# A change to a kernel

A Trainium2 kernel in Tile for eight cores. Each change is traced through the code before it is run; then its result is given, and at the end why.

## The inputs

From the reference program:

~~~python
kernel_name = 'mk_perceiver_d1_seqx_r2_ba9054'
~~~

The reference program's inputs, by name, type and shape, before any split over the cores:

~~~text
x: bfloat16 [64, 32, 512]
ctx_1024: bfloat16 [64, 257, 512]
mask_Bx1x1xS2_fk0: bfloat16 [64, 1, 1, 257]
L0_xattn_Wq: bfloat16 [512, 512]
L0_xattn_bq: bfloat16 [512]
L0_xattn_Wk: bfloat16 [512, 512]
L0_xattn_bk: bfloat16 [512]
L0_xattn_Wv: bfloat16 [512, 512]
L0_xattn_bv: bfloat16 [512]
L0_xattn_Wo: bfloat16 [512, 512]
L0_xattn_bo: bfloat16 [512]
L0_attn_in_proj_w: bfloat16 [512, 2048]
L0_attn_conv_w: bfloat16 [1024, 1, 4]
L0_attn_conv_b: bfloat16 [1024]
L0_attn_x_proj_w: bfloat16 [1024, 33]
L0_attn_dt_w: bfloat16 [1024]
L0_attn_dt_b: bfloat16 [1024]
L0_attn_A_log: bfloat16 [1024, 16]
L0_attn_D: bfloat16 [1024]
L0_attn_out_proj_w: bfloat16 [1024, 512]
L0_ffn_w1: bfloat16 [2048, 512]
L0_ffn_b1: bfloat16 [2048]
L0_ffn_w2: bfloat16 [512, 2048]
L0_ffn_b2: bfloat16 [512]
~~~

## The kernel

This version passes the check below. Parts that the changes do not touch are left out, as marked.

~~~python
import ml_dtypes
import numpy as np
import concourse.bass as bass
import concourse.tile as tile
from concourse import mybir
AF = mybir.ActivationFunctionType
OP = mybir.AluOpType
AX = mybir.AxisListType
BF = mybir.dt.bfloat16
F32 = mybir.dt.float32
PSUM = bass.MemoryType.PSUM
DRAM = bass.MemoryType.DRAM
R = 8
NB = 8
T = 32
D = 512
KEYS = 257
G = 4
E = 1024
N = 16
FT = 16
MAGIC = 12582912.0
# ... lines 23 to 33 left out
def _tables():
# ... lines 35 to 37 left out
    ident = np.eye(128)
# ... lines 39 to 43 left out
def kernel(tc, ins, outs):
    nc = tc.nc
    PE, V, S, P, SY = nc.tensor, nc.vector, nc.scalar, nc.gpsimd, nc.sync
# ... lines 47 to 52 left out
    dr = tc.tile_pool(name="dr", bufs=1, space=DRAM)
    with cst as c, dr as dp:
        ta = c.tile([128, 256], BF, name="ta")
        ident, bmask = ta[:, 0:128], ta[:, 128:256]
        identf = c.tile([128, 128], F32, name="identf")
        onesf = c.tile([128, 128], F32, name="onesf")
        onesb = c.tile([1, 128], BF, name="onesb")
        x_sb = c.tile([128, 2, D], BF, name="x_sb")
        x2 = c.tile([128, 2, D], F32, name="x2")
# ... lines 62 to 69 stand in the diff
        res = c.tile([128, 2, D], BF, name="res")
        resg0 = c.tile([128, R, D], BF, name="resg0")
        resg1 = c.tile([128, R, D], BF, name="resg1")
# ... lines 73 to 85 stand in the diff
        al = c.tile([128, 8, N], BF, name="al")
        V.memset(onesf[:], 1.0)
        V.memset(onesb[:], 1.0)
        V.memset(eps_t[:, 0:1], EPS_LN)
# ... lines 90 to 95 stand in the diff
            shared_outs=[wg[:], wsg[:], mxg[:], mxg2[:], resg0[:], resg1[:]],
            sems=5,
        ) as cc:
            sem_w, sem_m1, sem_m2, sem_r0, sem_r1 = cc.sems
            def layernorm(pool, src, stats, dst, ai):
                V.bn_stats(stats[:, 0:6], src)
                V.bn_aggr(stats[:, 6:8], stats[:, 0:6])
# ... lines 103 to 112 stand in the diff
                tc.tile_pool(name="as", bufs=2, space=PSUM) as p_s,
                tc.tile_pool(name="apv", bufs=1, space=PSUM) as p_pv,
            ):
                ctxl = at.tile([8, D], BF, name="ctxl")
                wmine = at.tile([128, 2048], BF, name="wmine")
                KTl = at.tile([128, G, NB], BF, name="KTl")
                ctxTl = at.tile([128, 4, NB], BF, name="ctxTl")
                wq = at.tile([128, 4, D], BF, name="wq", tag="e4")
                wk = at.tile([128, 4, D], BF, name="wk")
                wv = at.tile([128, 4, D], BF, name="wv")
                wo = at.tile([128, 4, D], BF, name="wo")
                bo = at.tile([1, D], BF, name="bo")
                bqkv = at.tile([12, 128], BF, name="bqkv")
                bT = at.tile([128, 12], F32, name="bT")
                Vl = at.tile([8, D], BF, name="Vl")
                Vlms = [at.tile([128, 2, G, 128], BF, name=f"Vlm{i}") for i in range(2)]
                Pls = [at.tile([128, 128], BF, name=f"Pl{i}") for i in range(2)]
                mk = at.tile([128, NB, KEYS], BF, name="mk")
                xn = at.tile([128, 2, D], BF, name="xn", tag="e2")
                xnT = at.tile([128, 4, 256], BF, name="xnT")
# ... lines 133 to 139 stand in the diff
                def load_ctx(b):
# ... lines 141 to 165 stand in the diff
                    SY.dma_start(out=dtb[:], in_=ins["L0_attn_dt_b"][:].partition_broadcast(128))
                    SY.dma_start(out=tb[:], in_=tab_b[:, :])
# ... lines 168 to 218 stand in the diff
                SY.dma_start(out=w2n[:], in_=ins["L0_ffn_w2"][:, :])
                def weights_quant():
                    V.tensor_reduce(ws[:, 0:2], w1n[:], AX.X, OP.max, apply_absolute_value=True)
                    V.tensor_reduce(ws[0:64, 2:3], w2n[:], AX.X, OP.max, apply_absolute_value=True)
# ... lines 223 to 228 stand in the diff
                        w1f = at.tile([128, D], F32, name="w1f", tag=f"wf2{j}")
                        P.tensor_scalar(w1f[:], w1n[:, j], ws[:, 6 + j:7 + j], MAGIC, OP.mult, OP.add)
                        P.tensor_scalar(w1i[:, j], w1f[:], -MAGIC, 1.0, OP.add, OP.mult)
                    p1 = p_mm.tile([128, 1024], BF, name="mm")
                    for j in range(2):
                        for k in range(4):
                            PE.transpose(p1[:, k * 256 + j * 128:k * 256 + j * 128 + 128],
                                         w1i[:, j, k * 128:(k + 1) * 128], ident)
                    V.tensor_scalar(wmine[:, 0:1024], p1[:], 127.0, -128.0, OP.min, OP.max)
                    w2i = at.tile([64, 2048], BF, name="w2i", tag="wi")
                    for j in range(4):
                        s = slice(512 * j, 512 * j + 512)
                        w2f = at.tile([64, 512], F32, name="w2f", tag=f"wf2{j % 2}")
                        P.tensor_scalar(w2f[:], w2n[:, s], ws[0:64, 8:9], MAGIC, OP.mult, OP.add)
                        P.tensor_scalar(w2i[:, s], w2f[:], -MAGIC, 1.0, OP.add, OP.mult)
                    p2 = p_mm.tile([128, 1024], BF, name="mm")
# ... lines 245 to 265 stand in the diff
                    for e in range(8):
                        PE.transpose(pt[:, e * 128:(e + 1) * 128], alr[:, e].rearrange("p b n -> p (b n)"), ident)
                    S.activation(Abc[:], pt[:], AF.Exp)
                ctxTs, KTs, VVs, st_b = {}, {}, {}, {}
                def ctx_t(b):
                    if b not in ctx:
                        load_ctx(b)
                    ctxTs[b] = aw.tile([128, 4, 256], BF, name="ctxT")
                    pc = p_tr.tile([128, 1024], BF, name="tr")
                    for k in range(4):
                        for j in range(2):
# ... lines 277 to 282 stand in the diff
                        pk = p_mm.tile([128, 512], F32, name="mm")
                        for g in (2 * gp, 2 * gp + 1):
                            for k in range(4):
                                PE.matmul(pk[:, (g % 2) * 256:(g % 2) * 256 + 256], wk[:, k, g * 128:(g + 1) * 128],
                                          ctxTs[b][:, k, :], start=(k == 0), stop=(k == 3))
                        for g in (2 * gp, 2 * gp + 1):
                            S.activation(KT[:, g, 0:256], pk[:, (g % 2) * 256:(g % 2) * 256 + 256],
                                         AF.Identity, bias=bT[:, 4 + g:5 + g])
                    P.tensor_copy(KT[:, :, 256], KTl[:, :, b])
                    if b % 2 == 0:
                        for g in range(G):
                            SY.dma_start(out=Vlms[b // 2 % 2][g:g + 1, :, g, :], in_=Vl[b:b + 2, g * 128:(g + 1) * 128])
                def v_proj(b):
                    VV = VVs[b] = aw.tile([128, 2, D], BF, name="VV")
                    for j in range(2):
                        pv = p_mm.tile([128, 512], F32, name="mm")
                        for k in range(4):
                            PE.matmul(pv[:], ctxTs[b][:, k, j * 128:(j + 1) * 128], wv[:, k, :],
                                      start=(k == 0), stop=(k == 3))
                        S.activation(VV[:, j, :], pv[:], AF.Copy)
                def scores(b, gs):
# ... lines 304 to 309 left out
                    mkf, Pb, sm, _ = st_b[b]
# ... lines 311 to 326 left out
                    pt0 = p_tp.tile([128, 1024], BF, name="tp")
# ... lines 328 to 338 left out
                def pv_out(b):
                    PT, PTl = st_b[b]
                    po = p_pv.tile([128, G, 128], F32, name="pv")
                    for g in range(G):
                        for k in range(2):
                            PE.matmul(po[:, g, :], VVs[b][:, k, g * 128:(g + 1) * 128], PT[:, k, g, :],
                                      start=(k == 0), stop=False)
                        PE.matmul(po[:, g, :], Vlms[b // 2 % 2][:, b % 2, g, :], PTl[:], start=False, stop=True)
                    for h in range(4):
                        s = slice(32 * h, 32 * h + 32)
                        V.tensor_tensor(OT[s].rearrange("p g (t b) -> p g t b", b=NB)[:, :, :, b],
                                        po[s, :, 32 * h:32 * h + 32],
# ... lines 351 to 359 stand in the diff
                        if b:
                            pv_out(b - 1)
                        scores(b, (2, 3))
# ... lines 363 to 378 stand in the diff
                    for g in range(G):
                        PE.matmul(pp[:], OT[:, g, a * 128:(a + 1) * 128], wo[:, g, :],
# ... lines 381 to 389 stand in the diff
                uT = m.tile([128, 8, 24 + 256], BF, name="uT")
                xcT = m.tile([128, 8, 256], BF, name="xcT")
                zT = m.tile([128, 8, 256], BF, name="zT")
                zt = m.tile([128, 4, 128], BF, name="zt")
                bc_ = m.tile([128, 2, 33], F32, name="bc_")
# ... lines 395 to 400 left out
                dt = m.tile([128, 2, E], BF, name="dt")
                dtp = m.tile([128, 2, E], F32, name="dtp")
                dtx = m.tile([128, 2, E], BF, name="dtx")
                yvT = m.tile([128, 8, 256], BF, name="yvT")
                st = m.tile([128, 2, 8], F32, name="st")
                ph = tc.tile_pool(name="mps", bufs=2, space=PSUM)
# ... lines 407 to 412 stand in the diff
                        pt = bank("mm", BF)
                        for k in range(4):
                            PE.transpose(pt[:, k * 128:(k + 1) * 128], xn2[:, a, k * 128:(k + 1) * 128], ident)
                        V.tensor_copy(xnT2[:, :, sl[a]], pt[:, 0:512].rearrange("p (k t) -> p k t", k=4))
                    def proj(a, q, off, tag):
                        pu = bank(tag)
                        for e in range(4):
                            for k in range(4):
                                o = off + (4 * q + e) * 128
                                PE.matmul(pu[:, e * 128:(e + 1) * 128], win[:, k, o:o + 128], xnT2[:, k, sl[a]],
                                          start=(k == 0), stop=(k == 3))
                        return pu
                    def u_proj(a):
                        for q in range(2):
                            pu = proj(a, q, 0, f"h{q}")
                            o = uT[:, 4 * q:4 * q + 4, 24 + a * 128:152 + a * 128]
                            i = pu[:].rearrange("p (e t) -> p e t", e=4)
                            if q == 0:
# ... lines 431 to 462 stand in the diff
                        px = bank("h0" if a == 0 else "mm", BF)
                        for e in range(8):
                            PE.transpose(px[:, e * 128:(e + 1) * 128], xcT[:, e, sl[a]], ident)
                        V.tensor_tensor(dtx[:, a], dt[:, a], px[:], OP.mult)
                        V.tensor_tensor(b3(Cx[:, a]), b3(bmask), bc_[:, a, 16:32].unsqueeze(1).to_broadcast([128, NB, N]), OP.mult)
                        pct = bank("mm", BF)
                        PE.transpose(pct[:, 0:128], Cx[:, a], ident)
                        V.tensor_copy(Cm[:, a], pct[:, 0:128])
                        V.tensor_tensor(cbd[:, a, 0:16], bc_[:, a, 0:16], bc_[:, a, 16:32], OP.mult)
                        V.tensor_reduce(cbd[:, a, 16:17], cbd[:, a, 0:16], AX.X, OP.add)
                        V.tensor_scalar(dcb[:, a], ident, cbd[:, a, 16:17], None, OP.mult)
                    dAs = {}
                    def make_dA(t):
                        db = mw.tile([128, E], BF, name="db")
                        q0 = (t % 16) * NB
                        SY.dma_start(out=db[:], in_=dt[q0:q0 + NB, t // 16].unsqueeze(1).to_broadcast([NB, N, E]))
# ... lines 479 to 496 stand in the diff
                        a, tl = t // 16, t % 16
                        if t % 8 == 0:
                            py = bank("y")
                            toks = slice(t * 8, t * 8 + 64)
                            for e in range(8):
# ... lines 502 to 507 left out
                        for hf in range(2):
# ... lines 509 to 512 left out
                            if t < T - 1:
                                hh = bank(f"h{hf}")
                                PE.matmul(hh[:], Wd[:, a, tl * 128:(tl + 1) * 128], dtx[:, a, s], start=True, stop=(t == 0))
                                if t > 0:
                                    PE.matmul(hh[:], ident, g[:], start=False, stop=True)
                                h_prev[hf] = hh
                            if t > 0:
                                for e in range(4):
                                    o = (4 * hf + e) * 64 + (t % 8) * 8
# ... lines 522 to 530 stand in the diff
                        if tl == 15:
                            po = bank("mm")
                            for e in range(8):
# ... lines 534 to 568 stand in the diff
                                    OP.subtract, OP.mult)
                V.tensor_tensor(mxs[:, 4:5], mxs[:, 2:3], mxs[:, 3:4], OP.max)
                def global_max(src, gathered, sem, dst):
                    inc = cc.remote_dma_broadcast_einops(gathered[:], src, remote_sem=sem, repeat="R p f -> S p R f")
                    cc.wait_inc(sem, inc, acquire=[gathered[:]])
                    V.tensor_reduce(hm[:, FT:FT + 1], gathered[:, :, 0], AX.X, OP.max)
                    V.tensor_scalar(dgm[:], identf[:], hm[:, FT:FT + 1], None, OP.mult)
                    ps = p_sm.tile([128, 128], F32, name="sm")
                    PE.matmul(ps[:], onesf[:], dgm[:], start=True, stop=True)
                    V.tensor_reduce(hm[:, FT + 1:FT + 2], ps[:], AX.X, OP.max)
# ... lines 579 to 584 stand in the diff
                        S.activation(ln3[:, a], ln3[:, a], AF.Identity, bias=magic[:], scale=q[:, 1:2])
                    else:
                        V.tensor_scalar(ln3[:, a], ln3[:, a], q[:, 1:2], MAGIC, OP.mult, OP.add)
                    V.tensor_scalar(xi[:, a], ln3[:, a], MAGIC, MAGIC, OP.max, OP.subtract)
                    for k in range(4):
                        PE.transpose(px[:, a * 512 + k * 128:a * 512 + k * 128 + 128],
                                     xi[:, a, k * 128:(k + 1) * 128], ident)
# ... lines 592 to 602 stand in the diff
                    for j in range(2):
                        for k in range(4):
                            PE.matmul(pm[:, j * 256:(j + 1) * 256],
                                      wg[:, r, k * 256 + j * 128:k * 256 + j * 128 + 128], xiT[:, k, :],
                                      start=(k == 0), stop=(k == 3))
                    for j in range(2):
                        S.activation(u[:, 2 * r + j, :], pm[:, j * 256:(j + 1) * 256], AF.Relu,
                                     bias=b1[:, 3, 2 * r + j:2 * r + j + 1], scale=wsg[:, r, j:j + 1])
# ... lines 611 to 617 stand in the diff
                P.tensor_scalar(r8(sc2[:]), sw2, q[:, 2:3], 1.0, OP.mult, OP.mult)
                P.tensor_tensor(b2i[:], b2i[:], sc2[:], OP.mult)
                for a in range(2):
                    P.tensor_tensor(x3b[:, a], x3[:, a], b2i[:], OP.add)
                for i in range(8):
                    s = u[:, 2 * i:2 * i + 2, :]
                    if i % 2:
                        S.activation(s, s, AF.Identity, bias=magic[:], scale=q[:, 4:5])
                    else:
                        V.tensor_scalar(s, s, q[:, 4:5], MAGIC, OP.mult, OP.add)
                    V.tensor_scalar(hi[:, 2 * i:2 * i + 2, :], s, MAGIC + 255.0, MAGIC, OP.min, OP.subtract)
                for a in range(2):
                    pm = p_mm.tile([128, 512], F32, name="mm")
# ... lines 631 to 638 stand in the diff
        ov = out[:, :, :].rearrange("(r b) (a t) d -> a t b r d", r=R, a=2)
        for a, rg in ((0, resg0), (1, resg1)):
            for r in range(R):
                (SY if r % 2 else S).dma_start(out=ov[a, :, :, r], in_=rg[:, r])
~~~

## The check

Each version is built for the chip and then run in the instruction-level simulator with its race detector on. The run must end, and the outputs must be finite and agree with the reference within bounds. A version can fail by a data race, a semaphore race, a deadlock, NaN or inf, wrong values, a read of memory that it has not written, or a refusal by the build. The simulator fills memory that was never written with NaN and refuses most reads of bytes that still belong to an earlier tile. Tile gives a tile its slot at its first write; tiles of one tag take their slots in the order in which the code first writes them, while other ready work may be reordered; a deadlock over slots is found when the kernel is built.

## Change 1, to the kernel above

~~~diff
--- before.py
+++ after.py
@@ -62,8 +62,8 @@
         x3 = c.tile([128, 2, D], F32, name="x3")
         eps_t = c.tile([128, 2], F32, name="eps_t")
         wg = c.tile([128, R, 2048], BF, name="wg")
-        wsg = c.tile([128, R, 66], F32, name="wsg")
-        wsmine = c.tile([128, 66], F32, name="wsmine")
+        wsg = c.tile([128, R, 132], F32, name="wsg")
+        wsmine = c.tile([128, 132], F32, name="wsmine")
         mxs = c.tile([128, 8], F32, name="mxs")
         mxg = c.tile([128, R, 1], F32, name="mxg")
         mxg2 = c.tile([128, R, 1], F32, name="mxg2")
@@ -73,13 +73,17 @@
         win = c.tile([128, 4, 2 * E], BF, name="win")
         wout = c.tile([128, 8, D], BF, name="wout")
         wxp = c.tile([128, 8, 33], BF, name="wxp")
-        cw6 = c.tile([128, 8, 6], BF, name="cw6")
-        cbd8 = c.tile([16, 128], BF, name="cbd8")
+        cw6 = c.tile([128, 8, 6], F32, name="cw6")
+        cbd8 = c.tile([8, 768], BF, name="cbd8")
         cdiag = c.tile([128, 8, 6, 128], BF, name="cdiag")
-        onesw = c.tile([128, 128], BF, name="onesw")
+        onesw = c.tile([128, 512], BF, name="onesw")
         tb = c.tile([128, 2048], BF, name="tb")
         b1n = c.tile([16, 128], BF, name="b1n")
         b2 = c.tile([128, D], BF, name="b2")
+        b2r = c.tile([128, D], F32, name="b2r")
+        b1 = c.tile([128, 4, FT], F32, name="b1")
+        magic = c.tile([128, 1], F32, name="magic")
+        V.memset(magic[:], MAGIC)
         dtw = c.tile([128, E], BF, name="dtw")
         dtb = c.tile([128, E], BF, name="dtb")
         Abc = c.tile([128, E], BF, name="Abc")
@@ -90,6 +94,9 @@
         V.memset(eps_t[:, 1:2], -0.5)
         V.memset(onesw[:], 1.0)
         SY.dma_start(out=ta[:], in_=tab_a[:, :])
+        SY.dma_start(out=cbd8[:, 0:512], in_=ins["L0_attn_conv_w"][:, 0, :].rearrange("(k p) m -> k (p m)", p=128))
+        SY.dma_start(out=cbd8[:, 512:640], in_=ins["L0_attn_conv_b"][:].rearrange("(k p) -> k p", p=128))
+        SY.dma_start(out=cbd8[:, 640:768], in_=ins["L0_attn_D"][:].rearrange("(k p) -> k p", p=128))
         SY.dma_start(out=x_sb[:], in_=ins["x"][:, :, :].rearrange("b (a t) d -> t b a d", a=2))
         with tc.collective(
             replica_groups=groups,
@@ -103,10 +110,13 @@
                 P.tensor_tensor(stats[:, 7:8], stats[:, 7:8], eps_t[:, 0:1], OP.add)
                 P.tensor_tensor(stats[:, 7:8], stats[:, 7:8], eps_t[:, 1:2], OP.pow)
                 V.tensor_scalar(dst, src, stats[:, 6:7], stats[:, 7:8], OP.subtract, OP.mult)
+            def warm(tile_, n):
+                for _ in range(n):
+                    PE.matmul(tile_[:], onesw[:, 0:128], onesw[:], start=True, stop=True)
             with (
                 tc.tile_pool(name="att", bufs=1) as at,
                 tc.tile_pool(name="attw", bufs=2) as aw,
-                tc.tile_pool(name="attc", bufs=4) as ac,
+                tc.tile_pool(name="attc", bufs=3) as ac,
                 tc.tile_pool(name="atr", bufs=1, space=PSUM) as p_tr,
                 tc.tile_pool(name="atp", bufs=1, space=PSUM) as p_tp,
                 tc.tile_pool(name="amm", bufs=3, space=PSUM) as p_mm,
@@ -133,7 +143,7 @@
                 Qb = at.tile([128, NB, G, 4, T], BF, name="Qb")
                 OT = at.tile([128, G, 256], BF, name="OT")
                 ws = at.tile([128, 12], F32, name="ws")
-                dg = at.tile([64, 64], F32, name="dg")
+                dg = at.tile([64, 128], F32, name="dg")
                 w_in = lambda k: ins[k][:, :].rearrange("(k p) m -> p k m", p=128)
                 c_in = ins["ctx_1024"]
                 ctx = {}
@@ -141,25 +151,21 @@
                     ctx[b] = ac.tile([128, 2, D], BF, name="ctx")
                     SY.dma_start(
                         out=ctx[b][:], in_=c_in[b, 0:256, :].rearrange("(k p) d -> p k d", p=128))
-                load_ctx(0)
-                SY.dma_start(out=wk[:], in_=w_in("L0_xattn_Wk"))
-                load_ctx(1)
-                SY.dma_start(out=wv[:], in_=w_in("L0_xattn_Wv"))
                 for i, nm in enumerate(("bq", "bk", "bv")):
                     SY.dma_start(out=bqkv[4 * i:4 * i + 4, :],
                                  in_=ins["L0_xattn_" + nm][:].rearrange("(g p) -> g p", p=128))
+                load_ctx(0)
+                SY.dma_start(out=wk[:], in_=w_in("L0_xattn_Wk"))
+                SY.dma_start(out=wq[:], in_=w_in("L0_xattn_Wq"))
                 SY.dma_start(out=ctxl[:], in_=c_in[:, 256, :])
-                SY.dma_start(out=wq[:], in_=w_in("L0_xattn_Wq"))
+                load_ctx(1)
+                SY.dma_start(out=wv[:], in_=w_in("L0_xattn_Wv"))
                 SY.dma_start(out=mk[:], in_=ins["mask_Bx1x1xS2_fk0"][:, 0, 0, :].partition_broadcast(128))
                 load_ctx(2)
-                load_ctx(3)
-                SY.dma_start(out=cw6[:, :, 0:4], in_=ins["L0_attn_conv_w"][:, 0, :].rearrange("(k p) m -> p k m", p=128))
-                SY.dma_start(out=cbd8[0:8, :], in_=ins["L0_attn_conv_b"][:].rearrange("(k p) -> k p", p=128))
-                SY.dma_start(out=cbd8[8:16, :], in_=ins["L0_attn_D"][:].rearrange("(k p) -> k p", p=128))
                 SY.dma_start(out=al[:], in_=ins["L0_attn_A_log"][:, :].rearrange("(k p) m -> p k m", p=128))
-                SY.dma_start(out=wo[:], in_=w_in("L0_xattn_Wo"))
-                SY.dma_start(out=bo[:], in_=ins["L0_xattn_bo"][None, :])
                 def late_loads():
+                    SY.dma_start(out=wo[:], in_=w_in("L0_xattn_Wo"))
+                    SY.dma_start(out=bo[:], in_=ins["L0_xattn_bo"][None, :])
                     SY.dma_start(out=win[:], in_=ins["L0_attn_in_proj_w"][:, :].rearrange("(k p) m -> p k m", p=128))
                     SY.dma_start(out=wxp[:], in_=ins["L0_attn_x_proj_w"][:, :].rearrange("(k p) m -> p k m", p=128))
                     SY.dma_start(out=dtw[:], in_=ins["L0_attn_dt_w"][:].partition_broadcast(128))
@@ -168,51 +174,60 @@
                     SY.dma_start(out=b1n[:], in_=ins["L0_ffn_b1"][:].rearrange("(f p) -> f p", p=128))
                     SY.dma_start(out=b2[:], in_=ins["L0_ffn_b2"][:].partition_broadcast(128))
                     SY.dma_start(out=wout[:], in_=ins["L0_attn_out_proj_w"][:, :].rearrange("(k p) m -> p k m", p=128))
-                P.memset(Qb[:], 0.0)
-                for v_ in Vlms + Pls:
-                    P.memset(v_[:], 0.0)
+                V.memset(Qb[:], 0.0)
                 V.tensor_copy(identf[:], ident)
-                ptb = p_tr.tile([128, 1024], BF, name="tr")
-                PE.transpose(ptb[:, 0:12], bqkv[:], ident[0:12, 0:12])
-                V.tensor_copy(bT[:], ptb[:, 0:12])
                 st = at.tile([128, 2, 8], F32, name="st")
                 for a in range(2):
                     layernorm(at, x_sb[:, a], st[:, a], xn[:, a], a)
-                pt = p_tr.tile([128, 1024], BF, name="tr")
-                for a in range(2):
+                for v_ in Vlms + Pls:
+                    P.memset(v_[:], 0.0)
+                ptb = p_tp.tile([128, 1024], BF, name="tp")
+                PE.transpose(ptb[:, 0:12], bqkv[:], ident[0:12, 0:12])
+                for k in range(6):
+                    src = cbd8[:, k:512:4] if k < 4 else cbd8[:, 128 * k:128 * k + 128]
+                    PE.transpose(ptb[:, 16 + 8 * k:24 + 8 * k], src, ident[0:8, 0:8])
+                V.tensor_copy(bT[:], ptb[:, 0:12])
+                V.tensor_copy(cw6[:], ptb[:, 16:64].rearrange("p (k e) -> p e k", k=6))
+                V.tensor_scalar(bT[:, 0:4], bT[:, 0:4], float(1.0 / np.sqrt(32.0)), None, OP.mult)
+                warm(p_s.tile([128, 512], F32, name="s"), 10)
+                def q_proj():
+                    pt = p_tp.tile([128, 1024], BF, name="tp")
+                    for a in range(2):
+                        for k in range(4):
+                            PE.transpose(pt[:, k * 256 + a * 128:k * 256 + a * 128 + 128],
+                                         xn[:, a, k * 128:(k + 1) * 128], ident)
+                    V.tensor_copy(xnT[:].rearrange("p k t -> p (k t)"), pt[:])
+                    for gp in range(2):
+                        pq = p_mm.tile([128, 512], F32, name="mm")
+                        for g in (2 * gp, 2 * gp + 1):
+                            for k in range(4):
+                                PE.matmul(pq[:, (g % 2) * 256:(g % 2) * 256 + 256], wq[:, k, g * 128:(g + 1) * 128],
+                                          xnT[:, k, :], start=(k == 0), stop=(k == 3))
+                        for g in (2 * gp, 2 * gp + 1):
+                            for h in range(4):
+                                s = slice(32 * h, 32 * h + 32)
+                                o = Qb[s, :, g, h, :]
+                                i = pq[s, (g % 2) * 256:(g % 2) * 256 + 256].rearrange("p (t b) -> p b t", b=NB)
+                                if h % 2:
+                                    V.tensor_scalar(o, i, float(1.0 / np.sqrt(32.0)), bT[s, g:g + 1], OP.mult, OP.add)
+                                else:
+                                    S.activation(o, i, AF.Identity, bias=bT[s, g:g + 1], scale=float(1.0 / np.sqrt(32.0)))
+                def leftover():
+                    pl = p_tp.tile([128, 1024], BF, name="tp")
                     for k in range(4):
-                        PE.transpose(pt[:, k * 256 + a * 128:k * 256 + a * 128 + 128],
-                                     xn[:, a, k * 128:(k + 1) * 128], ident)
-                V.tensor_copy(xnT[:].rearrange("p k t -> p (k t)"), pt[:])
-                V.tensor_scalar(bT[:, 0:4], bT[:, 0:4], float(1.0 / np.sqrt(32.0)), None, OP.mult)
-                for g in range(G):
-                    pq = p_mm.tile([128, 512], F32, name="mm")
+                        PE.transpose(pl[:, k * 8:k * 8 + 8], ctxl[:, k * 128:(k + 1) * 128], ident[0:8, 0:8])
+                    V.tensor_copy(ctxTl[:].rearrange("p k b -> p (k b)"), pl[:, 0:32])
+                    pk = p_mm.tile([128, 512], F32, name="mm")
+                    for g in range(G):
+                        for k in range(4):
+                            PE.matmul(pk[:, g * 8:g * 8 + 8], wk[:, k, g * 128:(g + 1) * 128], ctxTl[:, k, :],
+                                      start=(k == 0), stop=(k == 3))
+                    V.tensor_tensor(KTl[:], pk[:, 0:32].rearrange("p (g b) -> p g b", g=G),
+                                    bT[:, 4:8].unsqueeze(2).to_broadcast([128, G, NB]), OP.add)
+                    pv = p_mm.tile([128, 512], F32, name="mm")
                     for k in range(4):
-                        PE.matmul(pq[:, 0:256], wq[:, k, g * 128:(g + 1) * 128], xnT[:, k, :],
-                                  start=(k == 0), stop=(k == 3))
-                    for h in range(4):
-                        s = slice(32 * h, 32 * h + 32)
-                        o = Qb[s, :, g, h, :]
-                        i = pq[s, 0:256].rearrange("p (t b) -> p b t", b=NB)
-                        if h % 2:
-                            V.tensor_scalar(o, i, float(1.0 / np.sqrt(32.0)), bT[s, g:g + 1], OP.mult, OP.add)
-                        else:
-                            S.activation(o, i, AF.Identity, bias=bT[s, g:g + 1], scale=float(1.0 / np.sqrt(32.0)))
-                pl = p_tr.tile([128, 1024], BF, name="tr")
-                for k in range(4):
-                    PE.transpose(pl[:, k * 8:k * 8 + 8], ctxl[:, k * 128:(k + 1) * 128], ident[0:8, 0:8])
-                V.tensor_copy(ctxTl[:].rearrange("p k b -> p (k b)"), pl[:, 0:32])
-                pk = p_mm.tile([128, 512], F32, name="mm")
-                for g in range(G):
-                    for k in range(4):
-                        PE.matmul(pk[:, g * 8:g * 8 + 8], wk[:, k, g * 128:(g + 1) * 128], ctxTl[:, k, :],
-                                  start=(k == 0), stop=(k == 3))
-                V.tensor_tensor(KTl[:], pk[:, 0:32].rearrange("p (g b) -> p g b", g=G),
-                                bT[:, 4:8].unsqueeze(2).to_broadcast([128, G, NB]), OP.add)
-                pv = p_mm.tile([128, 512], F32, name="mm")
-                for k in range(4):
-                    PE.matmul(pv[0:8, :], ctxTl[:, k, :], wv[:, k, :], start=(k == 0), stop=(k == 3))
-                V.tensor_copy(Vl[:], pv[0:8, :])
+                        PE.matmul(pv[0:8, :], ctxTl[:, k, :], wv[:, k, :], start=(k == 0), stop=(k == 3))
+                    V.tensor_copy(Vl[:], pv[0:8, :])
                 w1n = at.tile([128, 2, D], BF, name="w1n", tag="e2")
                 w2n = at.tile([64, 2048], BF, name="w2n", tag="e4")
                 SY.dma_start(out=w1n[:], in_=ins["L0_ffn_w1"][:, :].rearrange("(j p) d -> p j d", p=128))
@@ -223,6 +238,7 @@
                     V.memset(ws[64:128, 2:3], 1.0)
                     V.tensor_scalar(ws[:, 3:6], ws[:, 0:3], EPS_Q, float(1.0 / 127.0), OP.max, OP.mult)
                     V.reciprocal(ws[:, 6:9], ws[:, 3:6])
+                    V.tensor_copy(wsmine[:, 2:4], ws[:, 6:8])
                     V.tensor_copy(wsmine[:, 0:2], ws[:, 3:5])
                     w1i = at.tile([128, 2, D], BF, name="w1i", tag="wi")
                     for j in range(2):
@@ -245,21 +261,15 @@
                     for f in range(FT):
                         PE.transpose(p2[:, f * 64:(f + 1) * 64], w2i[:, f * 128:(f + 1) * 128], ident[0:64, 0:64])
                     V.tensor_scalar(wmine[:, 1024:2048], p2[:], 127.0, -128.0, OP.min, OP.max)
-                    V.tensor_scalar(dg[:], identf[0:64, 0:64], ws[0:64, 5:6], None, OP.mult)
+                    V.tensor_scalar(dg[:, 0:64], identf[0:64, 0:64], ws[0:64, 5:6], None, OP.mult)
+                    V.tensor_scalar(dg[:, 64:128], identf[0:64, 0:64], ws[0:64, 8:9], None, OP.mult)
                     p3 = p_mm.tile([128, 512], F32, name="mm")
-                    PE.matmul(p3[:, 0:64], onesf[0:64, :], dg[:], start=True, stop=True)
-                    V.tensor_copy(wsmine[:, 2:66], p3[:, 0:64])
+                    PE.matmul(p3[:, 0:128], onesf[0:64, :], dg[:], start=True, stop=True)
+                    V.tensor_copy(wsmine[:, 4:132], p3[:, 0:128])
                     inc = cc.remote_dma_broadcast_einops(wg[:], wmine[:], remote_sem=sem_w, repeat="R p f -> S p R f")
                     inc += cc.remote_dma_broadcast_einops(wsg[:], wsmine[:], remote_sem=sem_w, repeat="R p f -> S p R f")
                     cc.wait_inc(sem_w, inc, acquire=[wg[:], wsg[:]])
                 def mamba_params():
-                    pt = p_mm.tile([128, 1024], BF, name="mm")
-                    PE.transpose(pt[:, 0:16], cbd8[:], ident[0:16, 0:16])
-                    V.tensor_copy(cw6[:, :, 4], pt[:, 0:8])
-                    V.tensor_copy(cw6[:, :, 5], pt[:, 8:16])
-                    for e in range(8):
-                        V.tensor_tensor(cdiag[:, e], ident.unsqueeze(1).to_broadcast([128, 6, 128]),
-                                        cw6[:, e, :].unsqueeze(2).to_broadcast([128, 6, 128]), OP.mult)
                     alr = at.tile([128, 8, NB, N], BF, name="alr")
                     P.tensor_copy(alr[:], al[:].unsqueeze(2).to_broadcast([128, 8, NB, N]))
                     pt = p_mm.tile([128, 1024], BF, name="mm")
@@ -277,6 +287,8 @@
                             PE.transpose(pc[:, k * 256 + j * 128:k * 256 + j * 128 + 128],
                                          ctx[b][:, j, k * 128:(k + 1) * 128], ident)
                     V.tensor_copy(ctxTs[b][:].rearrange("p k t -> p (k t)"), pc[:])
+                    if 3 <= b + 2 < NB:
+                        load_ctx(b + 2)
                 def k_proj(b):
                     KT = KTs[b] = aw.tile([128, G, KEYS], BF, name="KT")
                     for gp in range(2):
@@ -351,9 +363,15 @@
                                         bT[s, 8:12].unsqueeze(2).to_broadcast([32, G, T]), OP.add)
                 ctx_t(0)
                 k_proj(0)
+                q_proj()
+                leftover()
+                ctx_t(1)
                 v_proj(0)
-                ctx_t(1)
                 late_loads()
+                with tc.high_priority(-400):
+                    for e in range(8):
+                        for k in range(6):
+                            V.tensor_scalar(cdiag[:, e, k], ident, cw6[:, e, k:k + 1], None, OP.mult)
                 with tc.manual_schedule(engines={mybir.EngineType.PE}):
                     for b in range(NB):
                         scores(b, (0, 1))
@@ -363,16 +381,20 @@
                         if b + 1 < NB:
                             k_proj(b + 1)
                             v_proj(b + 1)
+                        if b == 2:
+                            with tc.high_priority(-600):
+                                mamba_params()
                         if b == 4:
                             with tc.high_priority(-600):
                                 weights_quant()
-                        if b == 5:
-                            with tc.high_priority(-600):
-                                mamba_params()
+                        if b == NB - 1:
+                            warm(p_mm.tile([128, 512], F32, name="mm"), 6)
                         p_trans(b)
                         if b + 2 < NB:
                             ctx_t(b + 2)
+                    warm(p_mm.tile([128, 512], F32, name="mm"), 4)
                     pv_out(NB - 1)
+                    warm(p_mm.tile([128, 512], F32, name="mm"), 4)
                 for a in range(2):
                     pp = p_mm.tile([128, 512], F32, name="mm")
                     PE.matmul(pp[:], onesb[:], bo[:], start=True, stop=False)
@@ -381,9 +403,9 @@
                                   start=False, stop=(g == 3))
                     V.tensor_tensor(x2[:, a], pp[:], x_sb[:, a], OP.add)
             with (
-                tc.tile_pool(name="mam", bufs=1) as m,
-                tc.tile_pool(name="mdA", bufs=4) as mw,
-                tc.tile_pool(name="mg", bufs=2) as mg,
+                tc.tile_pool(name="mam", bufs=1, reuse_waits="tile") as m,
+                tc.tile_pool(name="mdA", bufs=4, reuse_waits="tile") as mw,
+                tc.tile_pool(name="mg", bufs=2, reuse_waits="tile") as mg,
             ):
                 xn2 = m.tile([128, 2, D], BF, name="xn2")
                 xnT2 = m.tile([128, 4, 256], BF, name="xnT2")
@@ -407,6 +429,13 @@
                 with ph as pp:
                     bank = lambda tag, dt_=F32: pp.tile([128, 512 if dt_ == F32 else 1024], dt_, name=f"ps_{tag}", tag=tag)
                     P.memset(uT[:, :, 0:24], 0.0)
+                    P.tensor_tensor(b2r[:].rearrange("p (r d) -> p r d", r=R), b2[:].rearrange("p (r d) -> p r d", r=R),
+                                    wsg[:, :, 68:132], OP.mult)
+                    pb = pp.tile([128, 1024], BF, name="ps_mm", tag="mm")
+                    PE.transpose(pb[:, 0:16], b1n[:], ident[0:16, 0:16])
+                    V.tensor_copy(b1[:, 0, :], pb[:, 0:16])
+                    b1f = lambda i: b1[:, i, :].rearrange("p (r j) -> p r j", j=2)
+                    P.tensor_tensor(b1f(2), b1f(0), wsg[:, :, 2:4], OP.mult)
                     sl = [slice(0, 128), slice(128, 256)]
                     def norm_in(a):
                         layernorm(m, x2[:, a], st[:, a], xn2[:, a], a)
@@ -431,32 +460,29 @@
                                 V.tensor_copy(o, i)
                             else:
                                 S.activation(o, i, AF.Copy)
-                    def conv(a):
-                        for q in range(2):
-                            pc = bank("y")
-                            for e4 in range(4):
-                                e = 4 * q + e4
-                                for k in range(4):
-                                    PE.matmul(pc[:, e4 * 128:(e4 + 1) * 128], cdiag[:, e, k, :],
-                                              uT[:, e, a * 128 + k * 8:a * 128 + k * 8 + 128], start=(k == 0), stop=False)
-                                PE.matmul(pc[:, e4 * 128:(e4 + 1) * 128], cdiag[:, e, 4, :], onesw[:],
-                                          start=False, stop=True)
-                            S.activation(xcT[:, 4 * q:4 * q + 4, sl[a]], pc[:].rearrange("p (e t) -> p e t", e=4), AF.Silu)
-                    def z_proj(a):
-                        for q in range(2):
-                            pz = proj(a, q, E, "mm")
-                            S.activation(zt[:], pz[:].rearrange("p (e t) -> p e t", e=4), AF.Tanh, scale=0.5)
-                            V.scalar_tensor_tensor(zT[:, 4 * q:4 * q + 4, sl[a]], zt[:], 1.0,
-                                                   pz[:].rearrange("p (e t) -> p e t", e=4), OP.add, OP.mult)
+                    def conv(a, q):
+                        pc = bank("y")
+                        for e4 in range(4):
+                            e = 4 * q + e4
+                            for k in range(4):
+                                PE.matmul(pc[:, e4 * 128:(e4 + 1) * 128], cdiag[:, e, k, :],
+                                          uT[:, e, a * 128 + k * 8:a * 128 + k * 8 + 128], start=(k == 0), stop=False)
+                            PE.matmul(pc[:, e4 * 128:(e4 + 1) * 128], cdiag[:, e, 4, :], onesw[:, 0:128],
+                                      start=False, stop=True)
+                        S.activation(xcT[:, 4 * q:4 * q + 4, sl[a]], pc[:].rearrange("p (e t) -> p e t", e=4), AF.Silu)
+                    def z_proj(a, q):
+                        pz = proj(a, q, E, "mm")
+                        S.activation(zt[:], pz[:].rearrange("p (e t) -> p e t", e=4), AF.Tanh, scale=0.5)
+                        V.scalar_tensor_tensor(zT[:, 4 * q:4 * q + 4, sl[a]], zt[:], 1.0,
+                                               pz[:].rearrange("p (e t) -> p e t", e=4), OP.add, OP.mult)
                     def x_proj(a):
                         px = bank("mm")
                         for e in range(8):
                             PE.matmul(px[:, 0:33], xcT[:, e, sl[a]], wxp[:, e, :], start=(e == 0), stop=(e == 7))
                         V.tensor_copy(bc_[:, a, :], px[:, 0:33])
                         V.scalar_tensor_tensor(dtp[:, a], dtw[:], bc_[:, a, 32:33], dtb[:], OP.mult, OP.add)
-                        S.activation(dt[:, a], dtp[:, a], AF.Softplus)
+                    b3 = lambda ap: ap.rearrange("p (b n) -> p b n", b=NB)
                     def operators(a):
-                        b3 = lambda ap: ap.rearrange("p (b n) -> p b n", b=NB)
                         V.tensor_tensor(b3(Bx[:, a]), b3(bmask), bc_[:, a, 0:16].unsqueeze(1).to_broadcast([128, NB, N]), OP.mult)
                         V.tensor_tensor(Wd[:, a].rearrange("p (t m) -> p t m", t=16), tb[:].rearrange("p (t m) -> p t m", t=16),
                                         Bx[:, a].unsqueeze(1).to_broadcast([128, 16, 128]), OP.mult)
@@ -479,18 +505,26 @@
                         (V if t % 3 == 1 else P).tensor_tensor(db[:], db[:], Abc[:], OP.mult)
                         dAs[t] = mw.tile([128, E], BF, name="da")
                         S.activation(dAs[t][:], db[:], AF.Exp, scale=-1.0)
-                    norm_in(0)
-                    norm_in(1)
-                    u_proj(0)
-                    u_proj(1)
-                    conv(0)
-                    x_proj(0)
-                    conv(1)
-                    operators(0)
                     AHEAD = 3
-                    for t in range(1, 1 + AHEAD):
-                        make_dA(t)
-                    x_proj(1)
+                    with tc.manual_schedule(engines={mybir.EngineType.PE, mybir.EngineType.Activation}):
+                        warm(bank("y"), 6)
+                        norm_in(0)
+                        norm_in(1)
+                        u_proj(0)
+                        u_proj(1)
+                        conv(0, 0)
+                        conv(0, 1)
+                        conv(1, 0)
+                        x_proj(0)
+                        conv(1, 1)
+                        x_proj(1)
+                        S.activation(dt[:, 0], dtp[:, 0], AF.Softplus)
+                        S.activation(dt[:, 1], dtp[:, 1], AF.Softplus)
+                        operators(0)
+                        z_proj(0, 0)
+                        z_proj(0, 1)
+                        for t in range(1, 1 + AHEAD):
+                            make_dA(t)
                     h_prev = [None, None]
                     py = None
                     for t in range(T):
@@ -522,9 +556,9 @@
                                     PE.matmul(py[:, o:o + 8], g[:, e * 128:(e + 1) * 128], Cm[:, a, tl * 8:tl * 8 + 8],
                                               start=False, stop=(t % 8 == 7 and hf == 1 and e == 3))
                         if t == 1:
-                            z_proj(0)
                             operators(1)
-                            z_proj(1)
+                            z_proj(1, 0)
+                            z_proj(1, 1)
                         if t % 8 == 7:
                             V.scalar_tensor_tensor(yvT[:, :, toks], py[:].rearrange("p (e t) -> p e t", e=8), 0.5,
                                                    zT[:, :, toks], OP.mult, OP.mult)
@@ -534,35 +568,30 @@
                                 PE.matmul(po[:], yvT[:, e, sl[a]], wout[:, e, :], start=(e == 0), stop=(e == 7))
                             V.tensor_tensor_reduce(x3[:, a], po[:], x2[:, a], 1.0, -3.0e38, OP.add, OP.max, mxs[:, a:a + 1])
             with (
-                tc.tile_pool(name="ffn", bufs=1) as f_,
+                tc.tile_pool(name="ffn", bufs=1, reuse_waits="tile") as f_,
                 tc.tile_pool(name="ftr", bufs=1, space=PSUM) as p_tr,
                 tc.tile_pool(name="fsm", bufs=1, space=PSUM) as p_sm,
                 tc.tile_pool(name="fmm", bufs=3, space=PSUM) as p_mm,
+                tc.tile_pool(name="fw", bufs=1, space=PSUM) as p_w,
+                tc.manual_schedule(engines={mybir.EngineType.PE}),
             ):
                 ln3 = f_.tile([128, 2, D], F32, name="ln3")
                 xi = f_.tile([128, 2, D], BF, name="xi")
                 xiT = f_.tile([128, 4, 256], BF, name="xiT")
                 u = f_.tile([128, FT, 256], F32, name="u")
                 hi = f_.tile([128, FT, 256], BF, name="hi")
-                b1 = f_.tile([128, 4, FT], F32, name="b1")
                 b2i = f_.tile([128, D], F32, name="b2i")
                 sc2 = f_.tile([128, D], F32, name="sc2")
                 x3b = f_.tile([128, 2, D], F32, name="x3b")
-                b2r = f_.tile([128, D], F32, name="b2r")
                 dgm = f_.tile([128, 128], F32, name="dgm")
                 q = f_.tile([128, 8], F32, name="q")
                 hm = f_.tile([128, FT + 2], F32, name="hm")
-                magic = f_.tile([128, 1], F32, name="magic")
-                V.memset(magic[:], MAGIC)
-                pb = p_tr.tile([128, 1024], BF, name="tr")
-                PE.transpose(pb[:, 0:16], b1n[:], ident[0:16, 0:16])
-                V.tensor_copy(b1[:, 0, :], pb[:, 0:16])
                 sw1 = wsg[:, :, 0:2]
-                sw2 = wsg[:, :, 2:66]
+                sw2 = wsg[:, :, 4:68]
                 r8 = lambda ap: ap.rearrange("p (r d) -> p r d", r=R)
-                V.reciprocal(r8(b2r[:]), sw2)
-                P.tensor_tensor(b2r[:], b2r[:], b2[:], OP.mult)
                 st = f_.tile([128, 2, 8], F32, name="st")
+                scratch = p_w.tile([128, 512], F32, name="w")
+                warm(scratch, 16)
                 for a in range(2):
                     layernorm(f_, x3[:, a], st[:, a], ln3[:, a], a)
                     V.tensor_scalar(mxs[:, 2 + a:3 + a], mxs[:, a:a + 1], st[:, a, 6:7], st[:, a, 7:8],
@@ -579,6 +608,7 @@
                     V.tensor_scalar(dst[:, 0:1], hm[:, FT + 1:FT + 2], EPS_Q, float(1.0 / 255.0), OP.max, OP.mult)
                     V.reciprocal(dst[:, 1:2], dst[:, 0:1])
                 global_max(mxs[:, 4:5], mxg, sem_m1, q[:, 0:2])
+                warm(scratch, 8)
                 px = p_tr.tile([128, 1024], BF, name="tr")
                 for a in range(2):
                     if a:
@@ -592,11 +622,8 @@
                     V.tensor_scalar(xiT[:, :, a * 128:(a + 1) * 128],
                                     px[:, a * 512:(a + 1) * 512].rearrange("p (k t) -> p k t", k=4),
                                     255.0, None, OP.min)
-                b1f = lambda i: b1[:, i, :].rearrange("p (r j) -> p r j", j=2)
-                V.tensor_scalar(b1f(1), sw1, q[:, 0:1], None, OP.mult)
-                V.reciprocal(b1[:, 2, :], b1[:, 1, :])
-                V.tensor_tensor(b1[:, 1, :], b1[:, 0, :], b1[:, 2, :], OP.mult)
-                V.tensor_scalar(b1[:, 1, :], b1[:, 1, :], MAGIC, MAGIC, OP.add, OP.subtract)
+                V.tensor_scalar(b1[:, 1, :], b1[:, 2, :], q[:, 1:2], MAGIC, OP.mult, OP.add)
+                V.tensor_scalar(b1[:, 1, :], b1[:, 1, :], -MAGIC, None, OP.add)
                 V.tensor_tensor(b1f(3), b1f(1), sw1, OP.mult)
                 for r in range(R):
                     pm = p_mm.tile([128, 512], F32, name="mm")
@@ -611,7 +638,9 @@
                     V.tensor_reduce(hm[:, 2 * r:2 * r + 2], u[:, 2 * r:2 * r + 2, :], AX.X, OP.max)
                 V.tensor_reduce(mxs[:, 5:6], hm[:, 0:FT], AX.X, OP.max)
                 V.tensor_tensor(mxs[:, 5:6], mxs[:, 5:6], q[:, 0:1], OP.mult)
+                warm(scratch, 8)
                 global_max(mxs[:, 5:6], mxg2, sem_m2, q[:, 2:4])
+                warm(scratch, 8)
                 V.tensor_tensor(q[:, 4:5], q[:, 0:1], q[:, 3:4], OP.mult)
                 V.tensor_scalar(b2i[:], b2r[:], q[:, 3:4], MAGIC, OP.mult, OP.add)
                 P.tensor_scalar(b2i[:], b2i[:], -MAGIC, 1.0, OP.add, OP.mult)
@@ -631,8 +660,11 @@
                     for f in range(FT):
                         PE.matmul(pm[:], hi[:, f, a * 128:(a + 1) * 128], wg[:, :, 1024 + f * 64:1024 + (f + 1) * 64],
                                   start=(f == 0), stop=(f == FT - 1))
-                    V.tensor_tensor(ln3[:, a], pm[:], sc2[:], OP.mult)
-                    V.tensor_tensor(res[:, a], ln3[:, a], x3b[:, a], OP.add)
+                    hs = (slice(0, 256), slice(256, 512))
+                    for s in hs:
+                        V.tensor_tensor(ln3[:, a, s], pm[:, s], sc2[:, s], OP.mult)
+                    for s in hs:
+                        V.tensor_tensor(res[:, a, s], ln3[:, a, s], x3b[:, a, s], OP.add)
                     rg, sm_ = (resg0, sem_r0) if a == 0 else (resg1, sem_r1)
                     inc = cc.remote_dma_broadcast_einops(rg[:], res[:, a], remote_sem=sm_, repeat="R p f -> S p R f")
                     cc.wait_inc(sm_, inc, acquire=[rg[:]])
~~~

### Trace

1. The hunks in order.
- Constants: `wsg` and `wsmine` grow to 132 columns. `cw6` becomes F32, `cbd8` [8, 768] and `onesw` [128, 512]. `b2r`, `b1` and `magic` move into the constant pool.
- Three `cbd8` loads are added.
- `warm` is added, and the `attc` pool goes from 4 to 3 buffers. `dg` is widened to 128.
- Loads are reordered, and `wo`/`bo` move into `late_loads`.
- The setup matmuls become `q_proj()` and `leftover()`. The conv-weight transposes move into `ptb`.
- `weights_quant` also sends the reciprocals. `mamba_params` loses the `cdiag` part.
- `ctx_t` prefetches b + 2.
- The call order before the b loop changes, and `cdiag` is built there. One `warm` call enters the loop, and two stand after it.
- Mamba: pools get `reuse_waits`, `conv`/`z_proj` are split by q, and a manual schedule is added.
- FFN: pool `fw` is added, the bias arithmetic is rewritten, and the result is computed in halves.

2. Could `cbd8` be transposed from wrong columns? The load `"(k p) m -> k (p m)"` puts channel 128k+p, tap m at row k, column 4p+m. `cbd8[:, k:512:4]` therefore takes 128 elements of tap k. For k = 4 the slice is 512:640 (the bias), and for k = 5 it is 640:768 (D). Outputs land at `ptb[:, 16 + 8 * k:24 + 8 * k]`, which is 16:24 for k = 0 and 56:64 for k = 5. The read `ptb[:, 16:64]` is covered, and columns 12:16 are not read. The counts 12 and 8 are even and start on words, which the Trainium skill's PSUM page requires for 2-byte transposes to land at their own addresses. `cw6` in F32 then serves `V.tensor_scalar(cdiag[:, e, k], ident, cw6[:, e, k:k + 1], ...)` as a [128, 1] scalar. Closed.

3. Does `warm` overrun a bank? It writes [128, 512] F32, which is 2048 bytes, one bank, with `start=True, stop=True`; `onesw` is memset beforehand. The attention pools hold 1 + 1 + 3 + 2 + 1 = 8 banks, the same as before. In mamba, the four printed tags `mm`, `h0`, `h1`, `y` with two buffers make 8. FFN has 1 + 1 + 3 + 1 = 6. No overrun.

4. Does `attc` with three slots lose a context? `load_ctx(0)`, `(1)` and `(2)` fill it. `ctx_t(0)` has b + 2 = 2, so it loads nothing. `ctx_t(1)` loads 3 into the slot of context 0, whose transposes come earlier in `ctx_t(0)`. `ctx_t(5)` loads 7, and `ctx_t(6)` stops at 8. Each load follows the last reader of its slot, so this closes.

5. Are `wq` and `xn` overwritten before `q_proj()`? `w2n` shares tag `e4` with `wq`, and `w1n` shares `e2` with `xn`. Their loads stand in the code before the call of `q_proj()`, which reads `wq` and `xn`. A tile's release depends on all its accessors, so the two loads wait for `q_proj`. `q_proj` needs `wq`, `xn`, `bT` and PSUM, none of which comes from `w1n` or `w2n`. There is no cycle in the printed lines, though the loads are held until then.

6. Who writes `KTl` before its first read? The old code had `V.tensor_tensor(KTl[:], pk[:, 0:32]...)` inline, ahead of `ctx_t(0)` and `k_proj(0)`. That block is removed, and the same line now stands inside `def leftover()`, which runs only where it is called. The calls now read:
`ctx_t(0)`, `k_proj(0)`, `q_proj()`, `leftover()`, `ctx_t(1)`, `v_proj(0)`.
The body of `k_proj`, which the change does not alter, ends with `P.tensor_copy(KT[:, :, 256], KTl[:, :, b])`. For b = 0 this is emitted before `leftover()`, so `KTl[:, :, 0]` is read with no earlier write under that name.

7. Could the dependency tracking turn this round? Dependencies come from the access history in the order of the code. The read at b = 0 precedes the only write of `KTl`, so the relation recorded is a write after a read: the write in `leftover()` must follow the copy, not the other way round. No edge makes the copy wait for the value. Is there another writer, such as a memset? `Qb`, `Vlms` and `Pls` are memset, but `KTl` is not among them, and its only printed writer is in `leftover()`.

8. Does `Vl` have the same fault? In `k_proj(0)`, b % 2 == 0, so `SY.dma_start(out=Vlms[b // 2 % 2][g:g + 1, :, g, :], in_=Vl[b:b + 2, ...])` runs for g = 0..3. `Vl` is written only by `V.tensor_copy(Vl[:], pv[0:8, :])` in `leftover()`. So four DMAs read rows 0:2 of a tile without a write. For b = 1 only `KTl` is read, after `leftover()`, and for b = 2 both exist. The middle and last trips are sound; the first trip is not.

9. Do the scale columns agree? `wsmine` 0:2 holds scales, 2:4 their reciprocals, and 4:132 comes from `p3[:, 0:128]`, with 64 scales then 64 reciprocals. The readers use `wsg[:, :, 0:2]`, `2:4`, `4:68` and `68:132`. All 132 columns are written and broadcast with `cc.wait_inc(sem_w, inc, acquire=[wg[:], wsg[:]])`. The index sums agree.

10. Remaining places. `b1[:, 2]` and `b2r` are made on GpSimd from SBUF operands only, which is legal. In mamba, `x_proj(0)` follows `conv(0, 0)` and `conv(0, 1)`, and both Softplus calls follow their `dtp` writes. The result halves 0:256 and 256:512 cover D = 512 before the broadcast of `res[:, a]`. These close on their printed lines.

11. Weighing. Steps 6 to 8 give a fault on every schedule: the first `k_proj` reads `KTl` and `Vl` before any write in the code. Nothing else found competes. These bytes are unwritten (NaN in the simulator) or belong to no tile yet, as a tile gets its slot at its first write. The refusal of such a read is met before the NaN could travel into the scores and outputs. The remaining doubt is whether the builder already stumbles on a read of a tile without a slot. The forecast is a failure by a read of memory never written.

Verdict before the run: it reads memory that it has not written, or goes out of bounds (chance of passing: 4 in 100).

### Result

The version read memory that it had not written, or went out of bounds.

~~~text
concourse.bass_interp.WorkerFailure: Worker process crashed during simulation: 1 (exit code 1), 2 (exit code 1), 3 (exit code 1), 4 (exit code 1), 6 (exit code 1), 7 (exit code 1)
Worker 1 raised RuntimeError: Attempt to read data for sbuf tensor KTl_173 (id: 42) accessed memory that's uninitialized
(The other workers' errors are in this exception's `raised`, and on stderr.)
~~~

## Trying a fix

Steps 6 and 8 found it: the uninitialized `KTl_173` of worker 1 is the `KTl` that `k_proj(0)` copies before `leftover()` writes it, and `Vl` has the same slip. Calling `leftover()` ahead of `k_proj(0)` supplies both.

~~~diff
--- before.py
+++ after.py
@@ -363,7 +363,7 @@
                                         bT[s, 8:12].unsqueeze(2).to_broadcast([32, G, T]), OP.add)
                 ctx_t(0)
+                leftover()
                 k_proj(0)
                 q_proj()
-                leftover()
                 ctx_t(1)
                 v_proj(0)
~~~

With `leftover()` first, `KTl` and `Vl` have writers before the copy and the four DMAs, so both become ordinary reads after writes. Its inputs `wk`, `wv`, `ctxl` and `bT` are written above the calls. It still takes one `tp` and two `mm` tiles, and none of its work needs `k_proj(0)` or `q_proj()`, so no slot cycle appears. The main doubt is a later fault, perhaps under `reuse_waits`, that the early stop hid. Chance of passing: 80 in 100.

The patched version passed the check.

The run confirms that the check passes once `leftover()` precedes `k_proj(0)`; the patched version was not run on a chip. The patch cures the fault for `KTl` and `Vl` by order alone. It gives up the placing of `k_proj(0)` and `q_proj()` first: their `tp` and `mm` tiles now come after those of `leftover()`, whose `pv` matmuls need the later `wv` load. No run tested the other hunks alone.

## Why change 1 failed

The deciding rule comes from the code and from Tile's tracking of accesses in program order: a read that stands before the only write is recorded as a write after a read, so nothing makes the reader wait for the value. Before the change, the inline block stood ahead of `ctx_t(0)` and `k_proj(0)` and so protected both reads.

A chip would be harmed (not run): column 256 of batch 0's `KT` would hold stale SBUF bytes as a key, and `Vlms` stale values. The code settles this.

The trace in hindsight. The forecast was right. Step 6 decided it by following the call order; step 7 excluded another printed writer and an ordering edge. One detail is inexact: step 6 says that `k_proj` ends with the `KTl` copy, but the `if b % 2 == 0` DMAs of step 8 follow it; the argument does not depend on this. Step 1 is inexact too in saying that the conv-weight transposes move into `ptb`: only those of the conv bias and of D move, while the four taps were loaded straight into `cw6` before, so their transposes are new. The result settles the doubt left in step 11, whether the builder stumbles first: the program was built, and the simulator refused the read. The second fault, `Vl` in step 8, is named by no printed message; in the patched version the moved call puts its write first too. Step 3 counted mamba's banks from the four printed tags, with some lines of that section left out.

To carry over. When inline setup code is moved into a function called later, list every tile it writes and check that each reader, including one at the end of an unchanged helper, is still emitted after the call on its first trip.
